# First key block of the attention operand built by the Vector engine, with the key DMAs, their semaphore counts and the PE issue order rearranged around it

A Trainium2 kernel in raw Bass, reviewed for correctness before it was run.

## The reference

~~~python
import numpy as np
import jax
import jax.numpy as jnp
def _softmax(x, axis=-1):
    return jax.nn.softmax(x, axis=axis)
def _gelu(x):
    return jax.nn.gelu(x, approximate=True)
def _silu(x):
    return jax.nn.silu(x)
def _sigmoid(x):
    return jax.nn.sigmoid(x)
def _layernorm(x, axis=-1, eps=1e-05):
    m = jnp.mean(x, axis=axis, keepdims=True)
    v = jnp.var(x, axis=axis, keepdims=True)
    return (x - m) / jnp.sqrt(v + eps)
def _scatter_add(tgt, idx, src, axis=0):
    return tgt.at[idx].add(src)
def _segment_sum(src, seg, n):
    return jax.ops.segment_sum(src, seg, n)
kernel_name = 'mk_flamingo_gated_d1_seqx_r4_7792cc'
def setup_inputs(seed: int=0):
    np.random.seed(seed)
    _w = jnp.asarray
    def _rec_inputs():
        import jax
        import jax.numpy as jnp
        _rk = jax.random.key(seed)
        x = -0.0003929 + 0.9999 * jax.random.normal(jax.random.fold_in(_rk, 1), (16, 128, 1024), jnp.float32)
        _lenS = 128 - jax.random.randint(jax.random.fold_in(_rk, 7), (16,), 0, max(1, 128 // 4) + 1, jnp.int32)
        _lenS2 = 128 - jax.random.randint(jax.random.fold_in(_rk, 8), (16,), 0, max(1, 128 // 4) + 1, jnp.int32)
        _ctx_4096P = jax.random.normal(jax.random.fold_in(_rk, 11), (16, 16, 1024), jnp.float32)
        _ctx_4096c = jax.random.dirichlet(jax.random.fold_in(_rk, 511), 0.3 * jnp.ones((16,), jnp.float32), (16, 128))
        _ctx_4096t = jnp.einsum('bsk,bkd->bsd', _ctx_4096c, _ctx_4096P)
        _ctx_4096t = _ctx_4096t * jax.lax.rsqrt(jnp.mean(jnp.square(_ctx_4096t)) + 1e-12) * 0.953939
        ctx_4096 = 2.81802e-05 + 1.00001 * (_ctx_4096t + 0.3 * jax.random.normal(jax.random.fold_in(_rk, 611), (16, 128, 1024), jnp.float32))
        _g = jax.random.normal(jax.random.fold_in(_rk, 9001), (2, 1), jnp.float32)
        _g = jnp.sign(_g) * jnp.maximum(jnp.abs(_g), 1.0) + (_g == 0) * 1.0
        g_xattn = _g[0]
        g_ffn = _g[1]
        return (x, ctx_4096, g_xattn, g_ffn)
    x, ctx_4096, g_xattn, g_ffn = _rec_inputs()
    def _L0_xattn_setup():
        import jax, jax.numpy as jnp
        import numpy as np
        EMBED = 1024
        HEADS = 32
        GROUP = 4
        KV_HEADS = HEADS // GROUP
        HEAD_DIM = EMBED // HEADS
        B, S = (2, 512)
        key = jax.random.key(seed)
        ks = jax.random.split(key, 7)
        scale = 0.02
        return {'queries': jax.random.normal(ks[0], (B, S, EMBED), dtype=jnp.float32), 'keys': jax.random.normal(ks[1], (B, S, EMBED), dtype=jnp.float32), 'values': jax.random.normal(ks[2], (B, S, EMBED), dtype=jnp.float32), 'Wq': jax.random.normal(ks[3], (EMBED, EMBED), dtype=jnp.float32) * scale, 'Wk': jax.random.normal(ks[4], (EMBED, KV_HEADS * HEAD_DIM), dtype=jnp.float32) * scale, 'Wv': jax.random.normal(ks[5], (EMBED, KV_HEADS * HEAD_DIM), dtype=jnp.float32) * scale, 'Wo': jax.random.normal(ks[6], (EMBED, EMBED), dtype=jnp.float32) * scale}
    _L0_xattn_all = _L0_xattn_setup()
    _L0_xattn_in = {k: v for k, v in _L0_xattn_all.items() if k in ('Wq', 'Wk', 'Wv', 'Wo')}
    del _L0_xattn_all
    def _L0_ffn_setup():
        import jax, jax.numpy as jnp
        import numpy as np
        D = 1024
        F = 2752
        B, S = (4, 512)
        key = jax.random.key(seed)
        k_x, k_g, k_u, k_d = jax.random.split(key, 4)
        scale = 0.02
        return {'x': jax.random.normal(k_x, (B, S, D), dtype=jnp.float32), 'W_gate': jax.random.normal(k_g, (F, D), dtype=jnp.float32) * scale, 'W_up': jax.random.normal(k_u, (F, D), dtype=jnp.float32) * scale, 'W_down': jax.random.normal(k_d, (D, F), dtype=jnp.float32) * scale}
    _L0_ffn_all = _L0_ffn_setup()
    _L0_ffn_in = {k: v for k, v in _L0_ffn_all.items() if k in ('W_gate', 'W_up', 'W_down')}
    del _L0_ffn_all
    return {'x': x, 'ctx_4096': ctx_4096, 'g_xattn': g_xattn, 'g_ffn': g_ffn, 'L0_xattn_Wq': _L0_xattn_in['Wq'], 'L0_xattn_Wk': _L0_xattn_in['Wk'], 'L0_xattn_Wv': _L0_xattn_in['Wv'], 'L0_xattn_Wo': _L0_xattn_in['Wo'], 'L0_ffn_W_gate': _L0_ffn_in['W_gate'], 'L0_ffn_W_up': _L0_ffn_in['W_up'], 'L0_ffn_W_down': _L0_ffn_in['W_down']}
def reference(x, ctx_4096, g_xattn, g_ffn, L0_xattn_Wq, L0_xattn_Wk, L0_xattn_Wv, L0_xattn_Wo, L0_ffn_W_gate, L0_ffn_W_up, L0_ffn_W_down):
    import jax
    import jax.numpy as jnp
    def _L0_xattn_ref(queries, keys, values, Wq, Wk, Wv, Wo):
        import jax, jax.numpy as jnp
        import numpy as np
        EMBED = 1024
        HEADS = 32
        GROUP = 4
        KV_HEADS = HEADS // GROUP
        HEAD_DIM = EMBED // HEADS
        B, S = (2, 512)
        b, s, _ = queries.shape
        q = (queries @ Wq).reshape(b, s, KV_HEADS, GROUP, HEAD_DIM)
        k = (keys @ Wk).reshape(b, s, KV_HEADS, HEAD_DIM)
        v = (values @ Wv).reshape(b, s, KV_HEADS, HEAD_DIM)
        scale = 1.0 / jnp.sqrt(jnp.asarray(HEAD_DIM, dtype=q.dtype))
        scores = jnp.einsum('bqhgd,bkhd->bhgqk', q, k) * scale
        attn = jax.nn.softmax(scores, axis=-1)
        out = jnp.einsum('bhgqk,bkhd->bqhgd', attn, v)
        out = out.reshape(b, s, EMBED)
        return out @ Wo
    def _L0_ffn_ref(x, W_gate, W_up, W_down):
        import jax, jax.numpy as jnp
        import numpy as np
        D = 1024
        F = 2752
        B, S = (4, 512)
        out_shape = x.shape[:-1] + (W_down.shape[0],)
        xt = x.reshape(-1, x.shape[-1])
        up = xt @ W_up.T
        gate = jax.nn.silu(xt @ W_gate.T)
        y = gate * up @ W_down.T
        return y.reshape(out_shape)
    x = x + jnp.tanh(g_xattn[0]) * _L0_xattn_ref(_layernorm(x, axis=-1), ctx_4096, ctx_4096, L0_xattn_Wq, L0_xattn_Wk, L0_xattn_Wv, L0_xattn_Wo)
    x = x + jnp.tanh(g_ffn[0]) * _L0_ffn_ref(_layernorm(x, axis=-1), L0_ffn_W_gate, L0_ffn_W_up, L0_ffn_W_down)
    return x
_drawn_inputs = setup_inputs
def setup_inputs(seed=0):
    import zlib
    import numpy as np
    out = dict(_drawn_inputs(seed))
    spreads = {}
    factors = {}
    for name, (base, spread) in spreads.items():
        noise = np.random.default_rng([zlib.crc32(name.encode()), seed]).standard_normal(out[name].shape)
        drawn = base * np.exp(spread * noise) if base else spread * noise
        out[name] = jnp.asarray(drawn.astype(out[name].dtype))
    for name, factor in factors.items():
        out[name] = (out[name] * factor).astype(out[name].dtype)
    return out
~~~

## The kernel before

This version passed the check below.

Parts that the change does not touch are left out, as marked.

~~~python
from contextlib import ExitStack
import concourse.bass as bass
from concourse import mybir
P = 128
BATCH, SEQ, D = 16, 128, 1024
HEADS, KV_HEADS, HD = 32, 8, 32
GQ = HEADS // KV_HEADS
F = 2752
EPS = 1e-5
SCALE = float(HD) ** -0.5
TOK = 512
NB = TOK // SEQ
NG = BATCH // NB
K8 = D // P
HALF = 512
NH = D // HALF
NQ = D // P
NKV = 2 * KV_HEADS * HD // P
NC = NQ + NKV
CS = 4
NO = D // P
RS = 4
UNITS = NB * NH * GQ
PAIRS = UNITS // 2
H2 = P // 2
YN = NB * NH
STEPS = UNITS + 5
COL_STEP = {5: 0, 6: 5, 7: 9, 8: 32, 9: 33}
ROW_STEP = {0: 1, 1: 13, 2: 17, 3: 21}
KB_DMAS = 12 * 16
NS = 2
KH = K8 // 2
QUADS = F // P
FR = F % P
FT = QUADS + 1
PROD = 7
PRODS = PROD * QUADS + 4
SPLITS = PROD * QUADS + 2
COMBS = 5 * QUADS + 1
TRIPS = 9
RING = 3
FIRST = (0, 3, 6)
TILES = (3, 3, 2)
PASSES = len(TILES)
STEPS_B = PASSES * FT
Y_AT = (0, 6, 12)
Y_ALL = 16
Y_BANK = ((0, 1, 2, 4, 3, 5), (0, 1, 2, 4, 3, 5), (0, 4, 3, 5))
Y_BEFORE = (None, (1, 2, 3, 4, 5, 6), (1, 4, 5, 6))
LAST_ORDER = (3, 0, 1, 2)
# ... lines 51 to 56 left out
ACT = mybir.ActivationFunctionType
ALU = mybir.AluOpType
AX_X = mybir.AxisListType.X
def gated_cross_attention_ffn(nc, x, ctx_t, wc, wr, wf, wm, wd, g_xattn, g_ffn, x1d, hd, out):
    with ExitStack() as ctx:
# ... lines 62 to 77 left out
        pt_l = at("pt_l", [P, 2, 4, 2 * P], F32R, o_x1 + 8192)
        kc_h = at("kc_h", [P, 2, TOK], F32R, o_kc)
        kc_l = at("kc_l", [P, 2, TOK], F32R, o_kc + 4096)
        vc_h = at("vc_h", [P, NB, 2 * P], F32R, o_vc)
        vc_l = at("vc_l", [P, NB, 2 * P], F32R, o_vc + 4096)
# ... lines 83 to 91 left out
        wc_raw = at("wc_raw", [P, 2, K8 * P], F32, o_wcr)
        kb_h = at("kb_h", [P, NB, HALF], F32R, o_kb)
        kb_l = at("kb_l", [P, NB, HALF], F32R, o_kb + 8192)
        ct_h = at("ct_h", [P, 2, K8, P], F32R, o_kb)
        ct_l = at("ct_l", [P, 2, K8, P], F32R, o_kb + 8192)
# ... lines 97 to 144 left out
        WIDE = TILES[0] * P
# ... lines 146 to 152 left out
        ps = ctx.enter_context(nc.psum_tensor("ps", [P, 8, HALF], F32))
        def sem(name):
            return ctx.enter_context(nc.semaphore(name))
# ... lines 156 to 167 left out
        x1_out = sem("x1_out")
        wc_hi, wc_lo = sem("wc_hi"), sem("wc_lo")
        wr_hi, wr_lo = sem("wr_hi"), sem("wr_lo")
        ct_hi, ct_lo = sem("ct_hi"), sem("ct_lo")
        first_hi, first_lo = sem("first_hi"), sem("first_lo")
        q_hi, q_lo = sem("q_hi"), sem("q_lo")
        pt_hi, pt_lo = sem("pt_hi"), sem("pt_lo")
        o_hi, o_lo = sem("o_hi"), sem("o_lo")
        v_hi, v_lo = sem("v_hi"), sem("v_lo")
        k_hi, k_lo = sem("k_hi"), sem("k_lo")
        xt1_hi, xt1_lo = sem("xt1_hi"), sem("xt1_lo")
        wc_used = sem("wc_used")
        o_first = sem("o_first")
        o_done = sem("o_done")
        s_done = sem("s_done")
        pt_done = sem("pt_done")
        pv_done = sem("pv_done")
        kv_done = sem("kv_done")
        kt_done = sem("kt_done")
        xt1_done = sem("xt1_done")
        passed = sem("passed")
        tg_ready = sem("tg_ready")
        kb_zero = sem("kb_zero")
        vp_zero = sem("vp_zero")
        kb_in = [sem(f"kb_in{b}") for b in range(NB)]
        vp_built = sem("vp_built")
        maxed = sem("maxed")
        exped = sem("exped")
        inverted = sem("inverted")
        normed = sem("normed")
        k_nat = sem("k_nat")
        x1_add = sem("x1_add")
        st1, st2 = sem("st1"), sem("st2")
        mv1_ready, mv2_ready = sem("mv1_ready"), sem("mv2_ready")
        mvx_ready = sem("mvx_ready")
        ve_ready = sem("ve_ready")
        rs1, rs2 = sem("rs1"), sem("rs2")
        xn1_ready = sem("xn1_ready")
        xa_in, xb_in = sem("xa_in"), sem("xb_in")
        xs_in = [sem("xs_in0"), sem("xs_in1")]
        x1_out3 = sem("x1_out3")
        xs_ready = sem("xs_ready")
        ts_ready = sem("ts_ready")
        xp_done = sem("xp_done")
        xp_hi, xp_lo = sem("xp_hi"), sem("xp_lo")
        fraw_in = [sem("fraw_in0"), sem("fraw_in1")]
        fs_ready = sem("fs_ready")
        w_hi, w_lo = sem("w_hi"), sem("w_lo")
        p_done = sem("p_done")
# ... lines 217 to 263 left out
        def _(sp):
# ... lines 265 to 267 left out
            def load_wr(g, i):
                if i > 0:
                    sp.wait_ge(wr_lo, g * NO + (i if i != 7 else 5))
                sp.dma_start(wr_raw[:, :], wr[i]).then_inc(wr_in, 16)
            def load_ct(G, b, src):
                if b >= 2:
                    sp.wait_ge(ct_lo, G * NB + (b - 1))
                sp.dma_start(ct_raw[:, b % 2, :], src).then_inc(ct_in[b % 2], 16)
            def load_xn(g, t):
                if t >= 2:
                    sp.sem_inc(passed, 1)
                    sp.wait_ge(x1_out, g * (16 * NB) + 16 * (t - 1) + 1)
                    sp.sem_inc(passed, 1)
                sp.dma_start(xn[:, t, :] if t < 2 else x1[:, t - 2, :], x[bass.ds(g * NB + (NB + t), 1), :, :].rearrange("o p n -> (o p) n")
                             ).then_inc(xn_in[t % 2], 16)
            def place_keys(g, a, b):
                if a == 0:
                    sp.wait_ge(kb_zero, g + 1)
                    sp.sem_inc(passed, 1)
                    sp.wait_ge(k_lo, g * NB + (b + 1))
                else:
                    sp.wait_ge(s_done, g * UNITS + (8 + 2 * b + 2))
                keys = slice(b * P, (b + 1) * P)
                for j in range(4):
                    src, cols = slice(j * HD, (j + 1) * HD), slice(j * P, (j + 1) * P)
                    sp.dma_start(kb_l[src, b, cols].bitcast(F32), kc_l[src, a, keys].bitcast(F32)).then_inc(kb_in[b], 16)
                    for half in range(2):
                        rows = slice(half * H2 + j % 2 * HD, half * H2 + j % 2 * HD + HD)
                        sp.dma_start(kb_h[rows, b, cols].bitcast(F32), kc_h[src, a, keys].bitcast(F32)).then_inc(kb_in[b], 16)
            def body(g, last):
                for b in range(NB):
                    place_keys(g, 0, b)
                load_wc(g, 4)
                load_wr(g, 0)
                load_wc(g, 5)
                load_wc(g, 6)
                load_wr(g, 1)
                load_wc(g, 7)
                if not last:
                    load_wc(g, 8)
                    load_wc(g, 9)
                place_keys(g, 1, 0)
                place_keys(g, 1, 1)
                load_wr(g, 2)
                place_keys(g, 1, 2)
                place_keys(g, 1, 3)
                load_wr(g, 3)
                load_wr(g, 4)
                if last:
                    sp.wait_ge(wc_used, NG * NQ)
                    sp.wait_ge(x1_out, 16 * 8 + 1)
                    sp.dma_start(xa[:, :, :], x1d[0:NB].rearrange("t p n -> p t n")).then_inc(xa_in, 16)
                    sp.dma_start(xb[:, :, :], x1d[NB:2 * NB].rearrange("t p n -> p t n")).then_inc(xb_in, 16)
                    load_fraw(0, 0, 0)
                sp.wait_ge(pt_done, g * UNITS + UNITS)
                for i in (5, 6):
                    sp.dma_start(wo_raw[:, i - 5, :], wr[i]).then_inc(wo_in[i - 5], 16)
                if not last:
                    load_xn(g, 0)
                    load_xn(g, 1)
# ... lines 328 to 333 left out
                load_wr(g, 7)
                src = x[g * NB:(g + 1) * NB] if last else x[bass.ds(g * NB, NB), :, :]
                sp.dma_start(x1[:, :, :], src.rearrange("t p n -> p t n")).then_inc(x1_in, 16)
                if not last:
                    for b in range(2, NB):
# ... lines 339 to 351 left out
            def load_fraw(s, c, i):
                par = c % 2
                if c == 0 and s > 0:
                    sp.wait_ge(xp_done, 28 * s + 21)
                elif c == 1 and s == 0:
                    sp.wait_ge(xp_done, 16)
                elif c == 1:
                    sp.wait_ge(y_done, y_count(s, 0, 0))
                elif c > 1:
                    sp.wait_ge(w_lo, splits(s, c - 2, i, PROD))
                if c == QUADS:
                    sp.dma_start(fraw[par][:, 0, :], wm[:, :]).then_inc(fraw_in[par], 16)
                else:
                    src = wf[c] if isinstance(i, int) else wf[bass.ds(i * 2 + c, 1), :, :].rearrange("o p n -> (o p) n")
                    sp.dma_start(fraw[par][:, :, :].rearrange("p a n -> p (a n)"), src).then_inc(fraw_in[par], 16)
            def load_xs(s, t):
                if t < 2:
# ... lines 369 to 380 left out
            def load_down(s, p, f, i):
                n = step(s, p, f)
                k = n % RING
                cols = slice(FIRST[p] * P, (FIRST[p] + TILES[p]) * P)
                wide = slice(0, TILES[p] * P)
                if p == 0 and f == 0:
                    sp.wait_ge(h_out, 16 * (FT * s + 2 * RING) + 1)
                elif p == 0 and f == 2 * RING:
                    sp.wait_ge(h_out, 16 * FT * (s + 1) + 1)
                if p == 0 and f == RING - 1:
# ... lines 391 to 393 left out
                if f == FT - 1:
                    sp.dma_start(hr[k][0:FR, wide], hd[s][f, 0:FR, cols]).then_inc(bh_in[k], 16)
                    sp.dma_start(hr[k][FR:2 * FR, wide], hd[s][f, 0:FR, cols]).then_inc(bm_in, 16)
                    sp.dma_start(dr[k][:, :], wd[f]).then_inc(bw_in[k], 16)
                elif isinstance(i, int):
                    sp.dma_start(hr[k][:, wide], hd[s][f, :, cols]).then_inc(bh_in[k], 16)
                    sp.dma_start(dr[k][:, :], wd[f]).then_inc(bw_in[k], 16)
                else:
                    sp.dma_start(hr[k][:, wide], hd[s][bass.ds(i * 3 + f, 1), :, cols].rearrange("o p n -> (o p) n")
                                 ).then_inc(bh_in[k], 16)
                    sp.dma_start(dr[k][:, :], wd[bass.ds(i * 3 + f, 1), :, :].rearrange("o p n -> (o p) n")
# ... lines 405 to 462 left out
            for h in range(2):
                cols = slice(h * HALF, (h + 1) * HALF)
                sp.dma_start(ct_raw[:, 0, cols], ctx_t[0, :, cols]).then_inc(ct_in[0] if h else ct_first, 16)
                for i in range(NKV):
                    sp.dma_start(kv_raw[:, i, cols], wc[NQ + i, :, cols]).then_inc(kv_in[i][h], 16)
            sp.dma_start(gates[:, 0:1], bass.AP(g_xattn.tensor, 0, [[0, P], [1, 1]])).then_inc(gates_in, 16)
            sp.dma_start(gates[:, 1:2], bass.AP(g_ffn.tensor, 0, [[0, P], [1, 1]])).then_inc(gates_in, 16)
# ... lines 470 to 486 left out
        def _(pool):
# ... lines 488 to 499 left out
            def body(g, last):
                pool.wait_ge(kv_done, g * NB + NB)
                pool.sem_inc(passed, 1)
                nc.gpsimd.memset(kb_h[:, :, :].bitcast(F32), 0.0)
                nc.gpsimd.memset(kb_l[:, :, :].bitcast(F32), 0.0).then_inc(kb_zero, 1)
                nc.gpsimd.memset(vp_h[:, :, :, :].bitcast(F32), 0.0)
                nc.gpsimd.memset(vp_l[:, :, :, :].bitcast(F32), 0.0).then_inc(vp_zero, 1)
# ... lines 507 to 599 left out
        def _(act):
# ... lines 601 to 632 left out
            def q_out(g, i):
                act.wait_ge(wc_used, g * NQ + (i + 1))
                copy(qo_h[0:H2, i, :], ps[0:H2, q_bank(i), :], SCALE)
                copy(qo_l[H2:P, i, :], ps[H2:P, q_bank(i), :], SCALE).then_inc(q_hi, 1)
            def pt_out(g, n):
                m, gi = n // 2, n % 2
# ... lines 639 to 657 left out
            def body(g, last):
# ... lines 659 to 681 left out
                if not last:
                    G = g + 1
# ... lines 684 to 799 left out
            def down_hi(s, p, f, i):
# ... lines 801 to 803 left out
                if f >= RING:
                    act.wait_ge(f_done, i * 3 + stepped(s, p, f - RING))
                elif p > 0 and f == RING - 1:
                    act.wait_ge(y_done, y_count(s, p, 0))
                elif p > 0:
                    act.wait_ge(f_done, stepped(s, p - 1, FT + f - RING))
                elif f == 1:
                    act.wait_ge(p_done, prods(s, QUADS - 1, 0, PROD))
                elif f == 2:
                    act.wait_ge(w_lo, SPLITS * (s + 1))
                act.wait_ge(bh_in[k], i * 16 + 16 * (n // RING + 1))
# ... lines 815 to 822 left out
            for h in range(2):
                ks, cols = slice(4 * h, 4 * h + 4), slice(h * HALF, (h + 1) * HALF)
                act.wait_ge(ct_in[0] if h else ct_first, 16)
                copy(ct_h[:, 0, ks, :], ct_raw[:, 0, cols].rearrange("p (k m) -> p k m", k=4)
                     ).then_inc(ct_hi if h else first_hi, 1)
                for i in range(NKV):
                    act.wait_ge(kv_in[i][h], 16)
                    copy(wc_h[:, i, ks, :], kv_raw[:, i, cols].rearrange("p (k m) -> p k m", k=4)
                         ).then_inc(wc_hi if h else first_hi, 1)
            split_ct(0, 1)
# ... lines 833 to 861 left out
            for s in range(NS):
# ... lines 863 to 875 left out
                for p in range(PASSES):
# ... lines 877 to 891 left out
                    down_hi(s, p, FT - 1, 0)
        @block.vector
        def _(dve):
            def minus(out, whole, hi):
                return nc.vector.tensor_tensor(out, whole, hi.bitcast(F32), ALU.subtract)
            def split_wc(g, i):
                dve.wait_ge(wc_hi, wcn(g, i) + 1)
# ... lines 899 to 903 left out
                minus(wr_l[:, i % RS, :], raw, wr_h[:, i % RS, :]).then_inc(wr_lo, 1)
            def split_ct(G, b):
                dve.wait_ge(ct_hi, G * NB + (b + 1))
                minus(ct_l[:, b % 2, :, :], ct_raw[:, b % 2, :].rearrange("p (k m) -> p k m", k=K8),
                      ct_h[:, b % 2, :, :]).then_inc(ct_lo, 1)
            def v_out(G, b):
                dve.wait_ge(v_hi, G * NB + (b + 1))
                minus(vc_l[:, b, :], ps[:, b % 2, 2 * P:4 * P], vc_h[:, b, :]).then_inc(v_lo, 1)
            def k_out(G, b):
                dve.wait_ge(k_hi, G * NB + (b + 1))
                minus(kc_l[:, :, b * P:(b + 1) * P], ps[:, 2 + b % 2, 0:2 * P].rearrange("p (a m) -> p a m", a=2),
                      kc_h[:, :, b * P:(b + 1) * P]).then_inc(k_lo, 1)
            def xt_out(G, t):
                for h in range(2):
                    dve.wait_ge(xt1_hi, G * 8 + (2 * t + h + 1))
                    where = (slice(None), slice(4 * h, 4 * h + 4), slice(t * P, (t + 1) * P))
                    minus(xt_l[where], ps[:, 4 + 2 * (t % 2) + h, :].rearrange("p (k m) -> p k m", k=4),
                          xt_h[where]).then_inc(xt1_lo, 1)
            def q_out(g, i):
                dve.wait_ge(q_hi, g * NQ + (i + 1))
                for q, rows, others in ((qo_h, slice(0, H2), slice(H2, P)), (qo_l, slice(H2, P), slice(0, H2))):
                    ins = nc.vector.scalar_tensor_tensor(q[others, i, :], ps[rows, q_bank(i), :], SCALE,
                                                         q[rows, i, :].bitcast(F32), ALU.mult, ALU.subtract)
                ins.then_inc(q_lo, 1)
            def build_vp(g, m):
                a, b = m // NB // 2, m % NB
                for vp, vc in ((vp_h, vc_h), (vp_l, vc_l)):
                    dst = bass.AP(vp, (m % 2) * 4 * P, [[8 * P, P], [P + HD, 4], [1, HD]])
                    ins = nc.vector.tensor_copy(dst, vc[:, b, a * P:(a + 1) * P].rearrange("p (j d) -> p j d", j=4).bitcast(F32))
                ins.then_inc(vp_built, 1)
            def row_max(g, n):
                dve.wait_ge(s_done, g * UNITS + (n + 1))
                nc.vector.tensor_reduce(nmx[:, n % 4, :], ps[:, n % 3, :].rearrange("p (j k) -> p j k", j=4),
                                        AX_X, ALU.max, negate=True).then_inc(maxed, 1)
            def invert(g, n):
                dve.wait_ge(exped, g * UNITS + (n + 1))
                nc.vector.reciprocal(rinv[:, n % 4, :], sums[:, n % 4, :]).then_inc(inverted, 1)
            def pt_out(g, n):
                m, gi = n // 2, n % 2
                dve.wait_ge(pt_hi, g * UNITS + (n + 1))
                where = (slice(None), m % 2, slice(None), slice(gi * P, (gi + 1) * P))
                minus(pt_l[where], ps[:, 3 + n % 2, :].rearrange("p (j q) -> p j q", j=4), pt_h[where]).then_inc(pt_lo, 1)
            def o_out(g, m):
                k, b = m // NB, m % NB
                dve.wait_ge(o_hi, g * PAIRS + (m + 1))
                where = (slice(None), slice(2 * k, 2 * k + 2), slice(b * P, (b + 1) * P))
                minus(qo_l[where], ps[:, 5, 0:2 * P].rearrange("p (g q) -> p g q", g=2), qo_h[where]).then_inc(o_lo, 1)
            def stats1(G, t, src):
                for h in range(2):
                    ins = nc.vector.bn_stats(st[:, t % 2, 6 * h:6 * h + 6], src[:, h * HALF:(h + 1) * HALF])
                ins.then_inc(st1, 1)
                dve.wait_ge(st1, G * NB + (t + 1))
                dve.sem_inc(passed, 1)
                nc.vector.bn_aggr(mv[:, t, :], st[:, t % 2, :]).then_inc(mv1_ready, 1)
            def normalise1(G, t, src):
                dve.wait_ge(rs1, G * NB + (t + 1))
                nc.vector.tensor_scalar(src, src, mv[:, t, 0:1], rstd[:, t:t + 1],
                                        ALU.subtract, ALU.mult).then_inc(xn1_ready, 1)
            def next_x(t):
                return xn[:, t, :] if t < 2 else x1[:, t - 2, :]
            def stats1_next(G, t):
                dve.wait_ge(xn_in[t % 2], (G - 1) * 32 + 16 * (t // 2 + 1))
                stats1(G, t, next_x(t))
            def add_attention(g, t, n):
                dve.wait_ge(o_done, g * NB + (n + 1))
                for d in range(NH):
                    place = x1[:, t, d * HALF:(d + 1) * HALF]
                    nc.vector.scalar_tensor_tensor(place, ps[:, 2 * t + d, :], tg[:, 0:1], place,
                                                   ALU.mult, ALU.add).then_inc(x1_add, 1)
                dve.wait_ge(x1_add, g * YN + (2 * n + 2))
                for h in range(2):
                    ins = nc.vector.bn_stats(st[:, t % 2, 6 * h:6 * h + 6], x1[:, t, h * HALF:(h + 1) * HALF])
                ins.then_inc(st2, 1)
                dve.wait_ge(st2, g * NB + (n + 1))
                dve.sem_inc(passed, 1)
                nc.vector.bn_aggr(mvx[:, t, :], st[:, t % 2, :]).then_inc(mvx_ready, 1)
                where = mv2[:, g * NB + t, :] if isinstance(g, int) else mv2[:, bass.ds(g * NB + t, 1), :].rearrange("p o n -> p (o n)")
                dve.wait_ge(mvx_ready, g * NB + (n + 1))
                nc.vector.tensor_copy(where, mvx[:, t, :]).then_inc(mv2_ready, 1)
            def body(g, last):
                k_out(g, 3)
                dve.wait_ge(vp_zero, g + 1)
                dve.wait_ge(v_lo, g * NB + NB)
                build_vp(g, 0)
                build_vp(g, 1)
                split_wc(g, 4)
                q_out(g, 0)
                q_out(g, 1)
                for n in range(STEPS + 1):
                    if n < UNITS:
                        row_max(g, n)
                    if 1 <= n < UNITS + 1:
                        invert(g, n - 1)
                    if n % 4 == 3 and n < UNITS - 8:
                        q_out(g, n // 4 + 2)
                    for i in COL_STEP:
                        if COL_STEP[i] + 1 == n and not (last and i >= NQ):
                            split_wc(g, i)
                    for i in ROW_STEP:
                        if ROW_STEP[i] + 1 == n:
                            split_wr(g, i)
                    if n >= 7 and n % 2 == 1:
                        m = (n - 7) // 2
                        o_out(g, m)
                        if m + 2 < PAIRS:
# ... lines 1009 to 1011 left out
                if last:
# ... lines 1013 to 1015 left out
                    for t in range(NB):
                        for h, where in enumerate((xa[:, t, :], xb[:, t, :])):
                            b = 4 * h + t
                            nc.vector.tensor_scalar(where, where, mv2[:, b, 0:1], rstd2[:, b:b + 1],
                                                    ALU.subtract, ALU.mult).then_inc(xs_ready, 1)
                for e in range(4):
                    split_wr(g, 4 + e)
                if not last:
                    G = g + 1
# ... lines 1025 to 1058 left out
            def normalise2(s, t):
                dve.wait_ge(rs2, s + 1)
                dve.wait_ge(xs_in[t % 2], 32 * (t // 2 + 1))
                for h in range(2):
                    b = 8 * s + 4 * h + t
                    where = xs[t % 2][:, h, :]
                    nc.vector.tensor_scalar(where, where, mv2[:, b, 0:1], rstd2[:, b:b + 1],
                                            ALU.subtract, ALU.mult).then_inc(xs_ready, 1)
            def first_tokens_lo(ns):
# ... lines 1068 to 1082 left out
            def make_u2(s, c, i):
                by = 3 * (c % 2) + 1
                dve.wait_ge(x1c_ready, ones(s, c, i) + 1)
                dve.wait_ge(p_done, prods(s, c, i, 2))
                nc.vector.tensor_tensor(u2[:, :], ps[:, by, :], x1c[:, :], ALU.add).then_inc(comb, 1)
            def make_g(s, c, i):
                bz = 3 * (c % 2) + 2
                dve.wait_ge(p_done, prods(s, c, i, 3))
                nc.vector.tensor_tensor(gg[:, :], ps[:, bz, :], x1c[:, :], ALU.add).then_inc(comb, 1)
            def make_c22(s, c, i):
                by = 3 * (c % 2) + 1
                dve.wait_ge(p_done, prods(s, c, i, 5))
                dve.wait_ge(comb, combs(s, c, i, 2))
                dve.wait_ge(h_ready, twos(s, c, i, 0))
                nc.vector.tensor_tensor(cc[:, 1, :], ps[:, by, :], gg[:, :], ALU.add).then_inc(comb, 1)
            def make_c12(s, c, i):
                bz = 3 * (c % 2) + 2
                dve.wait_ge(p_done, prods(s, c, i, 6))
                dve.wait_ge(h_out, ones(s, c, i) * 16 + 1)
                nc.vector.tensor_tensor(hb[:, 1, :], ps[:, bz, :], u2[:, :], ALU.add).then_inc(comb, 1)
            def make_c21(s, c, i):
                by = 3 * (c % 2) + 1
                dve.wait_ge(p_done, prods(s, c, i, 7))
                nc.vector.tensor_tensor(cc[:, 0, :], ps[:, by, :], x1c[:, :], ALU.add).then_inc(comb, 1)
            def quad(s, c, i):
                follow = (lambda j: weight_lo(s, c + 1, i, j)) if c + 1 < QUADS else (
# ... lines 1109 to 1146 left out
            def mixed(s):
# ... lines 1148 to 1150 left out
                dve.wait_ge(p_done, prods(s, QUADS, 0, 4))
                nc.vector.tensor_tensor(gg[:, :], ps[:, 5, :], x1c[:, :], ALU.add).then_inc(comb, 1)
            def down_lo(s, p, f, i):
                n = step(s, p, f)
# ... lines 1155 to 1166 left out
            def add_ffn(s, p):
                tiles = 8 * s + FIRST[p] + TILES[p]
                dve.wait_ge(xo_in, 16 * tiles)
                for idx in range(NH * TILES[p]):
                    dve.wait_ge(y_done, y_count(s, p, idx + 1))
                    place = xo[idx // NH][:, idx % NH * HALF:(idx % NH + 1) * HALF]
                    nc.vector.scalar_tensor_tensor(place, ps[:, Y_BANK[p][idx], :], tg[:, 1:2], place,
                                                   ALU.mult, ALU.add).then_inc(y_free, 1)
            nc.vector.memset(st[:, 0, :], 0.0).then_inc(comb, 10)
            dve.wait_ge(comb, 10)
            for h in range(2):
                ks, cols = slice(4 * h, 4 * h + 4), slice(h * HALF, (h + 1) * HALF)
                dve.wait_ge(ct_hi if h else first_hi, 1)
                minus(ct_l[:, 0, ks, :], ct_raw[:, 0, cols].rearrange("p (k m) -> p k m", k=4),
                      ct_h[:, 0, ks, :]).then_inc(ct_lo if h else first_lo, 1)
                for i in range(NKV):
                    dve.wait_ge(wc_hi if h else first_hi, i + (1 if h else 2))
                    minus(wc_l[:, i, ks, :], kv_raw[:, i, cols].rearrange("p (k m) -> p k m", k=4),
                          wc_h[:, i, ks, :]).then_inc(wc_lo if h else first_lo, 1)
            split_ct(0, 1)
# ... lines 1187 to 1264 left out
        def _(pe):
            def three(out, w_hi_, w_lo_, m_h, m_l, first, last, goes_on=False):
                pe.matmul(out, w_hi_, m_h, start=first, stop=False, skip_group_check=goes_on)
                pe.matmul(out, w_hi_, m_l, start=False, stop=False, skip_group_check=goes_on)
                return pe.matmul(out, w_lo_, m_h, start=False, stop=last, skip_group_check=goes_on)
            def column_tile(out, i, ks):
                hi, lo = column_slot(i)
                for k in ks:
                    ins = three(out, hi[:, k, :], lo[:, k, :], xt_h[:, k, :], xt_l[:, k, :],
                                k == 0, k == K8 - 1)
                return ins
            def q_tile(g, i, ks):
                if ks[0] == 0:
                    pe.wait_ge(wc_lo, wcn(g, i) + 1)
                    if i >= 4:
                        pe.wait_ge(q_lo, g * NQ + (i - 1))
                ins = column_tile(ps[:, q_bank(i), :], i, ks)
                if ks[-1] == K8 - 1:
                    ins.then_inc(wc_used, 1)
            def scores(g, n):
                k, b, gi = n // 8, n % 8 // 2, n % 2
                a, iq = k // 2, 2 * k + gi
                pe.wait_ge(q_lo, g * NQ + (iq + 1))
                if gi == 0:
                    pe.wait_ge(kb_in[b], g * (2 * KB_DMAS) + KB_DMAS * (a + 1))
                if n == 1:
                    pe.wait_ge(v_lo, g * NB + NB)
                elif n == 2:
                    pe.wait_ge(k_lo, g * NB + NB)
                if n >= 3:
                    pe.wait_ge(exped, g * UNITS + (n - 2))
                toks = slice(b * P, (b + 1) * P)
                for q, cols in ((qo_h, slice(0, 2 * P)), (qo_l, slice(2 * P, 4 * P))):
                    pe.matmul(ps[:, n % 3, cols], q[:, iq, toks], kb_h[:, b, cols], start=True, stop=False)
                    ins = pe.matmul(ps[:, n % 3, cols], q[:, iq, toks], kb_l[:, b, cols], start=False, stop=True)
                ins.then_inc(s_done, 1)
            def transpose_p(g, n):
                pe.wait_ge(normed, g * UNITS + (n + 1))
                if n >= 2:
                    pe.wait_ge(pt_lo, g * UNITS + (n - 1))
                for j in range(4):
                    ins = pe.transpose(ps[:, 3 + n % 2, j * P:(j + 1) * P], pb[:, n % 4, j * P:(j + 1) * P], ident[:, :])
                ins.then_inc(pt_done, 1)
            def weigh_values(g, m):
                pe.wait_ge(pt_lo, g * UNITS + (2 * m + 2))
                pe.wait_ge(vp_built, g * PAIRS + (m + 1))
                if m >= 1:
                    pe.wait_ge(o_lo, g * PAIRS + m)
                for j in range(4):
# ... lines 1314 to 1316 left out
            def o_part(e, t, d):
                toks, cols = slice(t * P, (t + 1) * P), slice(d * HALF, (d + 1) * HALF)
                return three(ps[:, 2 * t + d, :], qo_h[:, e, toks], qo_l[:, e, toks],
                             wr_h[:, e % RS, cols], wr_l[:, e % RS, cols], e == 0, e == NO - 1)
            def kv(G, b, ks=range(K8)):
                if ks[-1] == K8 - 1:
# ... lines 1323 to 1331 left out
            def kt(G, b):
                pe.wait_ge(k_nat, G * NB + (b + 1))
                if b >= 2:
                    pe.wait_ge(k_lo, G * NB + (b - 1))
                for a in range(2):
                    ins = pe.transpose(ps[:, 2 + b % 2, a * P:(a + 1) * P], kn[:, b % 2, a * P:(a + 1) * P], ident[:, :])
                ins.then_inc(kt_done, 1)
            def xt1(G, t, src):
                pe.wait_ge(xn1_ready, G * NB + (t + 1))
                for h in range(2):
                    if t >= 2:
                        pe.wait_ge(xt1_lo, G * 8 + (2 * (t - 2) + h + 1))
                    for c in range(4):
                        k = 4 * h + c
                        ins = pe.transpose(ps[:, 4 + 2 * (t % 2) + h, c * P:(c + 1) * P],
                                           src[:, k * P:(k + 1) * P], ident[:, :])
                    ins.then_inc(xt1_done, 1)
            def body(g, last):
                pe.wait_ge(xt1_lo, g * 8 + 8)
                pe.wait_ge(v_lo, g * NB + NB - 1)
                q_tile(g, 0, range(K8))
                kt(g, 3)
                q_tile(g, 1, range(K8))
                def q_part(w):
                    q_tile(g, 2 + w // 4, (w % 4 * 2, w % 4 * 2 + 1))
                q_part(0)
                q_part(1)
                for n in range(STEPS):
                    if n < UNITS - 10:
                        q_part(n + 2)
                    if n < UNITS:
                        scores(g, n)
                    if 3 <= n < UNITS + 3:
                        transpose_p(g, n - 3)
                    w = n - (UNITS - 10)
                    if 0 <= w < 4 * NH:
                        e, d = (w % 3, w // 3) if w < 6 else (3, w - 6)
                        if w == 0:
                            pe.wait_ge(o_lo, g * PAIRS + PAIRS // 2)
                        if e == 0:
                            pe.wait_ge(q_lo, g * NQ + (NQ - 1 + d))
                        if d == 0:
                            pe.wait_ge(wr_lo, g * NO + (e + 1))
                        o_part(e, NB - 1, d)
                    if n > UNITS:
                        if n == UNITS + 1:
                            pe.wait_ge(exped, g * UNITS + UNITS)
                        for w in (2 * (n - UNITS - 1), 2 * (n - UNITS - 1) + 1):
                            o_part(w // NH, 0, w % NH)
                    if n >= 6 and n % 2 == 0:
                        weigh_values(g, (n - 6) // 2)
                for e in range(4):
                    for d in range(NH):
                        o_part(e, 1, d)
                pe.wait_ge(o_lo, g * PAIRS + PAIRS)
                for e in range(4):
# ... lines 1388 to 1409 left out
                if not last:
                    G = g + 1
# ... lines 1412 to 1427 left out
            def first_tokens(n):
# ... lines 1429 to 1433 left out
                if j == 0:
                    pe.wait_ge(xs_ready, 8)
                elif j in (1, 2):
                    pe.wait_ge(ts_ready, 8)
                elif j == 4:
                    pe.wait_ge(ts_ready, 12)
                elif j == 6:
                    pe.wait_ge(ts_ready, 16)
                src, o = ((xa, 0), (t2, 0), (t1, 0), (xa, HALF), (xb, 0), (xb, HALF), (t4, 0))[j]
                for t in range(NB):
                    ins = pe.transpose(ps[:, 6 + n % 2, t * P:(t + 1) * P], src[:, t, o + k * P:o + (k + 1) * P], ident[:, :])
                ins.then_inc(xp_done, 1)
            def pair_tokens(s, t, j):
                n = 28 * s + PROD * t + j
                v = xs[t % 2]
                src = (v[:, 0, 0:HALF], ts[:, 1, :], ts[:, 0, :], v[:, 0, HALF:D], v[:, 1, 0:HALF], v[:, 1, HALF:D], ts[:, 2, :])
                pe.wait_ge(xp_lo, n - 1)
                pe.wait_ge(xs_ready, 8 * s + 2 * t + 2)
                pe.wait_ge(ts_ready, 16 * s + 4 * t + (0, 2, 1, 0, 3, 0, 4)[j])
                for k in range(KH):
                    ins = pe.transpose(ps[:, 6 + n % 2, k * P:(k + 1) * P], src[j][:, k * P:(k + 1) * P], ident[:, :])
                ins.then_inc(xp_done, 1)
            def product(s, c, i, n, jw, jx, bank, first, last, tokens=None):
# ... lines 1457 to 1464 left out
            def quad(s, c, i):
# ... lines 1466 to 1468 left out
                if not begin:
                    pe.wait_ge(silu, twos(s, c, i, 0))
                elif s > 0:
                    pe.wait_ge(xp_lo, 28 * s + 28)
                    pe.wait_ge(y_free, y_count(s - 1, PASSES - 1, 1))
# ... lines 1474 to 1595 left out
def kernel(x, ctx_4096, g_xattn, g_ffn, L0_xattn_Wq, L0_xattn_Wk, L0_xattn_Wv, L0_xattn_Wo,
# ... lines 1597 to 1618 left out
    for name, a in given.items():
        a = np.ascontiguousarray(a)
        arrays[f"in_{name}"] = a
        args.append(nc.dram_tensor(f"in_{name}", a.shape, mybir.dt.from_np(a.dtype), kind="ExternalInput").ap())
    x1d = nc.dram_tensor("x1d", (BATCH, SEQ, D), F32, kind="Internal").ap()
    hd = [nc.dram_tensor(f"hd{s}", (FT, P, D), F32, kind="Internal").ap() for s in range(NS)]
    out = nc.dram_tensor("out", (BATCH, SEQ, D), F32, kind="ExternalOutput").ap()
# ... lines 1626 to 1629 left out
~~~

## The change

At the start of each group, the scores wait for small DMAs that lay out the keys of all four batches in the block-diagonal operand `kb_h`/`kb_l`. This version has the Vector engine copy the first batch's keys into place with `build_kb`, signalled by a new semaphore `kb_first`, so that scores can begin sooner. The sync queue then issues a weight load first and interleaves the remaining key placements with the weight loads. PE issues each step's scores ahead of the next piece of the query projection.

~~~diff
--- before.py
+++ after.py
@@ -188,8 +188,9 @@
         passed = sem("passed")
         tg_ready = sem("tg_ready")
         kb_zero = sem("kb_zero")
         vp_zero = sem("vp_zero")
+        kb_first = sem("kb_first")
         kb_in = [sem(f"kb_in{b}") for b in range(NB)]
         vp_built = sem("vp_built")
         maxed = sem("maxed")
         exped = sem("exped")
@@ -294,13 +295,14 @@
                     for half in range(2):
                         rows = slice(half * H2 + j % 2 * HD, half * H2 + j % 2 * HD + HD)
                         sp.dma_start(kb_h[rows, b, cols].bitcast(F32), kc_h[src, a, keys].bitcast(F32)).then_inc(kb_in[b], 16)
             def body(g, last):
-                for b in range(NB):
-                    place_keys(g, 0, b)
                 load_wc(g, 4)
+                place_keys(g, 0, 1)
                 load_wr(g, 0)
                 load_wc(g, 5)
+                place_keys(g, 0, 2)
+                place_keys(g, 0, 3)
                 load_wc(g, 6)
                 load_wr(g, 1)
                 load_wc(g, 7)
                 if not last:
@@ -924,8 +926,18 @@
                 for q, rows, others in ((qo_h, slice(0, H2), slice(H2, P)), (qo_l, slice(H2, P), slice(0, H2))):
                     ins = nc.vector.scalar_tensor_tensor(q[others, i, :], ps[rows, q_bank(i), :], SCALE,
                                                          q[rows, i, :].bitcast(F32), ALU.mult, ALU.subtract)
                 ins.then_inc(q_lo, 1)
+            def build_kb(g):
+                dve.wait_ge(kb_zero, g + 1)
+                dve.wait_ge(k_lo, g * NB + 1)
+                for j in range(4):
+                    src, cols = slice(j * HD, (j + 1) * HD), slice(j * P, (j + 1) * P)
+                    nc.vector.tensor_copy(kb_l[src, 0, cols], kc_l[src, 0, 0:P].bitcast(F32))
+                    for half in range(2):
+                        rows = slice(half * H2 + j % 2 * HD, half * H2 + j % 2 * HD + HD)
+                        ins = nc.vector.tensor_copy(kb_h[rows, 0, cols], kc_h[src, 0, 0:P].bitcast(F32))
+                ins.then_inc(kb_first, 1)
             def build_vp(g, m):
                 a, b = m // NB // 2, m % NB
                 for vp, vc in ((vp_h, vc_h), (vp_l, vc_l)):
                     dst = bass.AP(vp, (m % 2) * 4 * P, [[8 * P, P], [P + HD, 4], [1, HD]])
@@ -980,8 +992,9 @@
                 where = mv2[:, g * NB + t, :] if isinstance(g, int) else mv2[:, bass.ds(g * NB + t, 1), :].rearrange("p o n -> p (o n)")
                 dve.wait_ge(mvx_ready, g * NB + (n + 1))
                 nc.vector.tensor_copy(where, mvx[:, t, :]).then_inc(mv2_ready, 1)
             def body(g, last):
+                build_kb(g)
                 k_out(g, 3)
                 dve.wait_ge(vp_zero, g + 1)
                 dve.wait_ge(v_lo, g * NB + NB)
                 build_vp(g, 0)
@@ -1285,9 +1298,14 @@
                 k, b, gi = n // 8, n % 8 // 2, n % 2
                 a, iq = k // 2, 2 * k + gi
                 pe.wait_ge(q_lo, g * NQ + (iq + 1))
                 if gi == 0:
-                    pe.wait_ge(kb_in[b], g * (2 * KB_DMAS) + KB_DMAS * (a + 1))
+                    if n == 0:
+                        pe.wait_ge(kb_first, g + 1)
+                    elif b == 0:
+                        pe.wait_ge(kb_in[0], g * KB_DMAS + KB_DMAS)
+                    else:
+                        pe.wait_ge(kb_in[b], g * (2 * KB_DMAS) + KB_DMAS * (a + 1))
                 if n == 1:
                     pe.wait_ge(v_lo, g * NB + NB)
                 elif n == 2:
                     pe.wait_ge(k_lo, g * NB + NB)
@@ -1356,12 +1374,12 @@
                     q_tile(g, 2 + w // 4, (w % 4 * 2, w % 4 * 2 + 1))
                 q_part(0)
                 q_part(1)
                 for n in range(STEPS):
+                    if n < UNITS:
+                        scores(g, n)
                     if n < UNITS - 10:
                         q_part(n + 2)
-                    if n < UNITS:
-                        scores(g, n)
                     if 3 <= n < UNITS + 3:
                         transpose_p(g, n - 3)
                     w = n - (UNITS - 10)
                     if 0 <= w < 4 * NH:
~~~

## The check

The check is the build for the chip, then a run in the instruction-level simulator with its race detector on. The run must end, and the outputs must be finite and agree with the reference within bounds. The ways it can end:

A. it passes
B. a data race: two accesses to the same memory (SBUF, PSUM or DRAM) that nothing orders, a PSUM bank conflict among them
C. a semaphore race: a wait that different increments can meet, or an increment or clear that is not ordered with a wait and can change what the wait sees
D. deadlock or hang: instructions wait on each other for ever, whether the build finds the cycle, the simulator stops, or the run times out
E. NaN or inf turns up in an output or on the way
F. wrong values: finite, but they differ from the reference by more than the check allows
G. a read of memory that was never written or still holds another tile's data, or an access out of bounds
H. the build refuses the kernel: no space, an operand or instruction that the hardware rules do not allow, or a check of the builder such as low-precision accumulation
I. the chip stops the program with an error

## The review, before the run

Constants: `NB` = 4, `NH` = 2, `GQ` = 4, so `UNITS` = 32. `KB_DMAS` = 192, which is 12 DMAs of 16.

**`build_kb` ordering.**
- It waits for `kb_zero` at g+1 (the Pool memsets are done) and `k_lo` at g*NB+1 (DVE's own write of `kc_l` for batch 0).
- `kc_h` comes from ACT. DVE has already waited on `k_hi` in `k_out(g, 0)`.
- `kb_first` sits on the last of 12 copies on an in-order engine, the same idiom as `build_vp`. Safe.
- It cannot block the group's start. Pool needs only `kv_done`, and DVE has finished the group's V splits by then. `kt(3)`, which `k_out(g, 3)` needs, does not depend on it.

**Operands.**
- Source and destination are both 32 partitions by 128 columns.
- Starts are multiples of 32, and each copy has one tensor input.
- The row and column placement repeats the DMA version exactly.
- F32R output from an F32 view is what `build_vp` already does. Safe.

**PE reorder.**
- `scores(n)` needs query tile 2*(n//8)+n%2. Tiles 0 and 1 are made before the loop.
- Tile 2 is finished by trip 1 and needed at n = 8. Tile 3 is finished by trip 5 and needed at n = 9. DVE evacuates them at n = 3 and n = 7.
- Banks 0, 1 and 2 keep their guards: `v_lo` before the loop, `v_lo` at n = 1, `k_lo` at n = 2. Safe.

**SP reorder.** Batches 1 to 3 still get both placements, so `kb_in[1..3]` rise by 384 per group. That matches `g * (2 * KB_DMAS) + KB_DMAS * (a + 1)`.

**`kb_in[0]`, the least trusted place.** With `place_keys(g, 0, 0)` gone, this semaphore rises only in `place_keys(g, 1, 0)`, by 192 per group. The reader is now:

`elif b == 0: pe.wait_ge(kb_in[0], g * KB_DMAS + KB_DMAS)`

This branch is taken whenever gi = 0, b = 0 and n is not 0, which means n = 8, 16 and 24. With k = n//8 and a = k//2:
- n = 0: k = 0, a = 0, waits on `kb_first`.
- n = 8: k = 1, a = 0, still uses the first-half keys that DVE built.
- n = 16 and 24: a = 1, use the keys placed by DMA.

The new threshold is right for n = 16 and 24 but wrong for n = 8. Take g = 0. At n = 8, PE waits for `kb_in[0]` >= 192.

Only `place_keys(0, 1, 0)` supplies that. It first executes `sp.wait_ge(s_done, g * UNITS + (8 + 2 * b + 2))`, so it waits for `s_done` >= 10. That wait guards the buffer until scores 8 and 9 have read the old keys.

`s_done` is incremented once per `scores` call, and PE has completed only scores 0 to 7, so it stands at 8. PE waits for SP's DMAs and SP waits for two scores that PE has not issued.

PE is in order, so nothing behind n = 8 can help. DVE then stops at `row_max(0, 8)`, waiting for `s_done` 9. The old count let n = 8 through, because its threshold with a = 0 was the first 192 increments. The wait should depend on a, with none or `kb_first` again for a = 0.

**Earlier failures.** Scores 2, 4 and 6 wait on `kb_in[1..3]` >= 192, and the first placements supply that. The later DMA overwrite of block 0 is ordered after `build_kb` through `kb_first`, the scores and `s_done`. One extra semaphore is unlikely to exceed the 256 that the Trainium skill's overview states. No race or refusal appears ahead of the stall, and numerics are never reached.

Chances: A 2%, B 2%, C 1%, D 92%, E 0.5%, F 1%, G 0.5%, H 1%, I 0%.

Forecast: D

## The result

The version deadlocked.

~~~text
DeadlockException: Deadlock detected!
simulate(): machine quiescent with 9 timeline(s) still parked — deadlock:
  core 0 I-1451: parked on SemWait { wait: SyncWait { sync_type: semaphore, id: 165, ant_name: Some("inverted"), wait_mode: sem_ge_reg, wait_value: None, wait_reg: Some("Pool_tmp_1448") }, receive_overhead_ns: 35 }
  core 0 I-1453: parked on DeviceAcquire { device: Engine { engine: Pool, component: WAIT_STAGE }, role: OTHER, parts: DeviceParts { mask: 65535, mode: 0 } }
  core 0 I-2161: parked on SemWait { wait: SyncWait { sync_type: semaphore, id: 148, ant_name: Some("pt_done"), wait_mode: sem_ge_reg, wait_value: None, wait_reg: Some("Activation_tmp_2116") }, receive_overhead_ns: 4 }
  core 0 I-281: parked on SemWait { wait: SyncWait { sync_type: semaphore, id: 125, ant_name: Some("wc_lo"), wait_mode: sem_ge_reg, wait_value: None, wait_reg: Some("SP_tmp_278") }, receive_overhead_ns: 0 }
  core 0 I-4470: parked on SemWait { wait: SyncWait { sync_type: semaphore, id: 147, ant_name: Some("s_done"), wait_mode: sem_ge_reg, wait_value: None, wait_reg: Some("DVE_tmp_4467") }, receive_overhead_ns: 7 }
  core 0 I-4472: parked on DeviceAcquire { device: Engine { engine: DVE, component: WAIT_STAGE }, role: OTHER, parts: DeviceParts { mask: 65535, mode: 0 } }
  core 0 I-4474: parked on DeviceAcquire { device: Engine { engine: DVE, component: WAIT_STAGE }, role: OTHER, parts: DeviceParts { mask: 65535, mode: 0 } }
  core 0 I-4476: parked on DeviceAcquire { device: Engine { engine: DVE, component: WAIT_STAGE }, role: OTHER, parts: DeviceParts { mask: 65535, mode: 0 } }
  core 0 I-7028: parked on SemWait { wait: SyncWait { sync_type: semaphore, id: 158, ant_name: Some("kb_in0"), wait_mode: sem_ge_reg, wait_value: None, wait_reg: Some("PE_tmp_7024") }, receive_overhead_ns: 12 }
  Core 0: DVE waits for PE, PE waits for SP, SP waits for DVE.
  The program has branches, so an instruction said to be still to come may never run.
  Core 0: DVE is stuck at I-4470 (TensorReduce, kernel.py:948): s_done (Sem147) is 8 and must be >= 9. PE I-6854 (Matmult, kernel.py:1317) adds 1 on each pass of its loop, and PE is stuck in that loop at I-7028; 63 more instructions would add to it.
  Core 0: PE is stuck at I-7028 (RegisterAlu, just before kernel.py:1316): kb_in0 (Sem158) is 0 and must be >= 192. SP I-287 (DMACopy, kernel.py:294) would add 16, but comes 2 instructions after I-281, where SP is stuck; 23 more instructions would add to it.
[cut]
~~~

## The repair

A later version passed the same check. Against the failing version:

~~~diff
--- before.py
+++ after.py
@@ -1293,19 +1293,19 @@
                         pe.wait_ge(q_lo, g * NQ + (i - 1))
                 ins = column_tile(ps[:, q_bank(i), :], i, ks)
                 if ks[-1] == K8 - 1:
                     ins.then_inc(wc_used, 1)
             def scores(g, n):
                 k, b, gi = n // 8, n % 8 // 2, n % 2
                 a, iq = k // 2, 2 * k + gi
                 pe.wait_ge(q_lo, g * NQ + (iq + 1))
                 if gi == 0:
-                    if n == 0:
+                    if a == 0 and b == 0:
                         pe.wait_ge(kb_first, g + 1)
                     elif b == 0:
                         pe.wait_ge(kb_in[0], g * KB_DMAS + KB_DMAS)
                     else:
                         pe.wait_ge(kb_in[b], g * (2 * KB_DMAS) + KB_DMAS * (a + 1))
                 if n == 1:
                     pe.wait_ge(v_lo, g * NB + NB)
                 elif n == 2:
                     pe.wait_ge(k_lo, g * NB + NB)
~~~

## Why

The fault is the choice of semaphore in `scores`:

`if n == 0:` / `pe.wait_ge(kb_first, g + 1)` / `elif b == 0:` / `pe.wait_ge(kb_in[0], g * KB_DMAS + KB_DMAS)`

With `k, b, gi = n // 8, n % 8 // 2, n % 2`, block 0 is entered (gi = 0) at n = 0, 8, 16 and 24. `a = k // 2` is 0 for the first two and 1 for the others. Block 0's keys with a = 0 are now built by `build_kb` and announced on `kb_first`. The DMAs fill block 0 only for a = 1. So n = 8 needs the same keys as n = 0, but the code sends it to the DMA semaphore.

The change also removed `place_keys(g, 0, 0)`, so `kb_in[0]` now rises only in `place_keys(g, 1, 0)`, by 12 × 16 = 192 per group. The tool's one instruction plus "23 more" for `kb_in0` fits 12 DMAs in each of two emitted bodies.

The stuck group is g = 0. The values fit: `s_done` is 8 and must be >= 9, and `kb_in0` is 0 and must be >= 192. In code order:

- **PE** has issued scores 0 to 7. At n = 8 it waits for `kb_in[0]` before that step's matmuls, so the ninth `s_done` increment never comes.
- **DVE** begins trip 8 with `row_max(g, 8)`, which waits for `s_done` >= 9. By `COL_STEP`, `split_wc` of tile 7 comes at trip 10, and of tiles 8 and 9 at trips 33 and 34. None is reached.
- **SP** is parked on `wc_lo`, shortly before the first DMA of `place_keys(g, 1, 0)`. The calls printed just before it are `load_wc(g, 8)` and `load_wc(g, 9)`. DVE makes the missing `wc_lo` increment in a later trip.

That is the printed circle: "DVE waits for PE, PE waits for SP, SP waits for DVE."

A second circle lies behind it. Even past `wc_lo`, `place_keys(g, 1, 0)` waits for `s_done` >= g * 32 + 10, which needs scores 8 and 9. SP had not reached that wait.

The repair changes one line: `if a == 0 and b == 0:`. Now n = 8 waits for `kb_first`, already met at n = 0, and n = 16 and 24 keep the DMA count. This cures the fault. Each wait now names the producer of the keys it reads, and the later overwrite of block 0 still waits for scores 8 and 9. The repaired version passed the whole check.

The body of `build_kb`, the new order of SP's loads and the move of `scores` ahead of `q_part` stand unchanged in the passing version. They do not cause the fault.

The body of `load_wc` is left out, so which load SP is parked in is not settled. `wc_raw` has two slots, so a wait by `load_wc(g, 9)` for tile 7's split is the likely reading. The Pool wait on `inverted` and the ACT wait on `pt_done` look like consequences, since DVE and PE produce those increments; their exact counts are not printed.

## On a chip

On a chip this should hang as well, because the circle is made of plain semaphore waits in the program and does not depend on timing. The Trainium skill's page on debugging hangs lists an unsatisfiable set of semaphore waits as a cause of kernel hangs; no chip run is shown.

## The review in hindsight

The review was right. The step that decided it was listing every n that takes the new `elif b == 0` branch (8, 16, 24), working out `a` for each, and comparing that with the only producer left for `kb_in[0]`. The run confirmed `s_done` at 8 and DVE at its wait for 9.

One link was placed wrongly. The review says "PE waits for SP's DMAs and SP waits for two scores that PE has not issued", taking SP to be at the `s_done` wait in `place_keys(g, 1, 0)`. The run shows SP earlier in its queue, on `wc_lo`, with DVE as the holder.

The printed lines pointed that way. `load_wc(g, 8)` and `load_wc(g, 9)` come before that placement, `wc_raw` has two slots, and `COL_STEP` puts tile 7's split at DVE trip 10, after the stuck `row_max`. The body of `load_wc` itself is left out. The `s_done` circle the review described is real but lies behind the one that was hit.

## What to carry to other kernels

When one of several producers of a buffer moves to another engine, list every consumer step that reads that producer's data and check that each wait for that data names the new semaphore, not only the first one. Recount the old semaphore from its remaining increments, and ask whether the instruction that supplies them waits, directly or through earlier entries in its queue, on the consumer itself. A special case keyed on the step number (`n == 0`) is suspect when the data is keyed on something coarser (here `a` and `b`).
